# A change to a kernel

A Trainium2 kernel in Tile. Each change is traced through the code before it is run; then its result is given, and at the end why.

## The kernel

This version passes the check below.

~~~python
from contextlib import ExitStack
import concourse.bass as bass
import concourse.tile as tile
from concourse import mybir
from concourse.bass import ds, ts
from concourse.masks import make_identity
from concourse._compat import with_exitstack
F32 = mybir.dt.float32
I32 = mybir.dt.int32
AF = mybir.ActivationFunctionType
ALU = mybir.AluOpType
AX = mybir.AxisListType
P = 128
H = 32
G = 8
R = H // G
D = 128
HALF = D // 2
THETA = 10000.0
MASKED = -3.0e38
LN_EPS = 1e-5
PRIOR_EPS = 1e-12
SCALING = 2.0
@with_exitstack
def postln_layer_kernel(
    ctx: ExitStack,
    tc: tile.TileContext,
    x: bass.AP,
    Wq: bass.AP,
    bq: bass.AP,
    Wk: bass.AP,
    bk: bass.AP,
    Wv: bass.AP,
    bv: bass.AP,
    Wo: bass.AP,
    bo: bass.AP,
    W_base: bass.AP,
    b_base: bass.AP,
    lora_A: bass.AP,
    lora_B: bass.AP,
    router_W: bass.AP,
    router_b: bass.AP,
    domain_prior: bass.AP,
    active: bass.AP,
    rope: bass.AP,
    out: bass.AP,
):
    nc = tc.nc
    B, S, HID = x.shape
    NT = B * S // P
    TPB = S // P
    KC = HID // P
    E_TOT, RK, _ = lora_A.shape
    O = W_base.shape[0]
    OC = O // P
    EA = active.shape[0]
    EAR = EA * RK
    NU = G * B
    BJ = O // P
    BLK = 32
    QB = P // BLK
    UNIT = S // BLK
    VG = 2
    VN = VG * D
    SCALE = 1.0 / float(D) ** 0.5
    xf = x.flatten_outer_dims()
    outf = out.flatten_outer_dims()
    const = ctx.enter_context(tc.tile_pool(name="const", bufs=1))
    wts = ctx.enter_context(tc.tile_pool(name="wts", bufs=2))
    work = ctx.enter_context(tc.tile_pool(name="work", bufs=2))
    small = ctx.enter_context(tc.tile_pool(name="small", bufs=8))
    ps_q = ctx.enter_context(tc.tile_pool(name="ps_q", bufs=2, space=bass.MemoryType.PSUM))
    ps_k = ctx.enter_context(tc.tile_pool(name="ps_k", bufs=1, space=bass.MemoryType.PSUM))
    ps_sc = ctx.enter_context(tc.tile_pool(name="ps_sc", bufs=2, space=bass.MemoryType.PSUM))
    ps_ctx = ctx.enter_context(tc.tile_pool(name="ps_ctx", bufs=2, space=bass.MemoryType.PSUM))
    ps_wo = ctx.enter_context(tc.tile_pool(name="ps_wo", bufs=1, space=bass.MemoryType.PSUM))
    dram = ctx.enter_context(tc.tile_pool(name="dram", bufs=2, space=bass.MemoryType.DRAM))
    x_sb = const.tile([P, NT, HID], F32, name="x_sb")
    xT = const.tile([P, KC, B * S], F32, name="xT")
    rope_sb = const.tile([P, 2, S], F32, name="rope_sb")
    bqkT = const.tile([P, H + G], F32, name="bqkT")
    bv_bc = const.tile([P, G * D], F32, name="bv_bc")
    wbT = const.tile([P, KC, O], F32, name="wbT")
    arT = const.tile([P, KC, EAR + EA], F32, name="arT")
    bmT = const.tile([EAR + 1, O], F32, name="bmT")
    lp_bc = const.tile([P, EA], F32, name="lp_bc")
    ident = const.tile([P, P], F32, name="ident")
    maskw = const.tile([P, S], F32, name="maskw")
    eps_sb = const.tile([P, 1], F32, name="eps_sb")
    zt = [const.tile([P, QB, TPB - 1 + par, QB, BLK], F32, name=f"zt_{par}") for par in range(2)]
    setup_stack = ExitStack()
    setup = setup_stack.enter_context(tc.tile_pool(name="setup", bufs=1))
    wqk = {}
    wos = {}
    wvs = {}
    def load_k(g):
        wk_g = wts.tile([P, KC, D], F32, tag="wk_g", name=f"wk_{g}")
        nc.sync.dma_start(out=wk_g, in_=Wk[:, ts(g, D)].rearrange("(c p) n -> p c n", p=P))
        wqk["k", g] = wk_g
    def load_q(g, pieces=1):
        wq_g = wts.tile([P, KC, R * D], F32, tag="wq_g", name=f"wq_{g}")
        n = R * D // pieces
        for k in range(pieces):
            nc.sync.dma_start(
                out=wq_g[:, :, ts(k, n)],
                in_=Wq[:, g * R * D + k * n : g * R * D + (k + 1) * n].rearrange("(c p) n -> p c n", p=P))
        wqk["q", g] = wq_g
    def load_wo(g):
        wo_g = wts.tile([P, R, HID], F32, tag="wo_g", name=f"wo_{g}")
        nc.sync.dma_start(out=wo_g, in_=Wo[ts(g, R * D), :].rearrange("(r p) n -> p r n", p=P))
        wos[g] = wo_g
    def load_wv(gg):
        wv_g = wts.tile([P, KC, VN], F32, tag="wv_g", name=f"wv_{gg}")
        nc.sync.dma_start(out=wv_g, in_=Wv[:, ts(gg, VN)].rearrange("(c p) n -> p c n", p=P))
        wvs[gg] = wv_g
    def load_x(t, n):
        nc.sync.dma_start(
            out=x_sb[:, t : t + n, :], in_=xf[t * P : (t + n) * P, :].rearrange("(t p) n -> p t n", p=P))
    make_identity(nc, ident)
    nc.gpsimd.memset(maskw, 0.0)
    tri = setup.tile([P, QB, BLK], F32, name="tri")
    nc.gpsimd.memset(tri, 0.0)
    nc.gpsimd.affine_select(
        out=tri, in_=tri, pattern=[[-BLK, QB], [-1, BLK]], compare_op=ALU.is_ge,
        fill=MASKED, base=0, channel_multiplier=1,
    )
    for r in range(QB):
        nc.gpsimd.tensor_copy(maskw[ts(r, BLK), S - BLK :], tri[ts(r, BLK), r, :])
    nc.gpsimd.memset(eps_sb, LN_EPS)
    for z in zt:
        nc.gpsimd.memset(z, 0.0)
    bqk = setup.tile([H + G, D], F32, name="bqk")
    nc.scalar.dma_start(out=bqk[:H, :], in_=bq.rearrange("(h d) -> h d", d=D))
    nc.scalar.dma_start(out=bqk[H:, :], in_=bk.rearrange("(h d) -> h d", d=D))
    for t in range(TPB):
        load_x(t, 1)
    load_q(0, R)
    load_k(0)
    nc.sync.dma_start(out=rope_sb, in_=rope[:, 2:4, :])
    load_wv(0)
    load_x(TPB, 2)
    load_x(TPB + 2, 2)
    nc.sync.dma_start(out=bv_bc, in_=bv.partition_broadcast(P))
    wb_sb = wts.tile([P, OC, HID], F32, tag="wo_g", name="wb_sb")
    nc.sync.dma_start(out=wb_sb, in_=W_base.rearrange("(c p) n -> p c n", p=P))
    bo_bc = setup.tile([P, HID], F32, name="bo_bc")
    nc.sync.dma_start(out=bo_bc, in_=bo.partition_broadcast(P))
    nc.sync.dma_start(out=bmT[EAR : EAR + 1, :], in_=b_base.rearrange("(a n) -> a n", a=1))
    load_wo(0)
    load_q(1)
    load_k(1)
    load_wv(1)
    act_e = setup.tile([EA, 1], I32, name="act_e")
    act_er = setup.tile([EAR, 1], I32, name="act_er")
    act_p = setup.tile([P, EA], I32, name="act_p")
    act2 = active.rearrange("(a o) -> a o", o=1)
    nc.gpsimd.dma_start(out=act_e, in_=act2)
    for a in range(EA):
        nc.gpsimd.dma_start(out=act_er[ts(a, RK), :], in_=active[a : a + 1].partition_broadcast(RK))
    nc.gpsimd.dma_start(out=act_p, in_=active.partition_broadcast(P))
    lane = setup.tile([P, 1], I32, name="lane")
    nc.gpsimd.iota(lane, pattern=[[0, 1]], base=0, channel_multiplier=1)
    a_act = setup.tile([EAR, HID], F32, name="a_act")
    r_act = setup.tile([EA, HID], F32, name="r_act")
    rb_act = setup.tile([EA, 1], F32, name="rb_act")
    pr_act = setup.tile([EA, 1], F32, name="pr_act")
    b_act = setup.tile([P, EA, BJ * RK], F32, name="b_act")
    def gather_experts():
        def non_negative(idx, n, m, name):
            lift = setup.tile([n, m], I32, name=f"lift_{name}")
            nc.vector.tensor_scalar(lift, idx, 0.0, float(E_TOT), ALU.is_lt, ALU.mult)
            full = setup.tile([n, m], I32, name=f"full_{name}")
            nc.vector.tensor_tensor(full, idx, lift, ALU.add)
            return full
        full_e = non_negative(act_e, EA, 1, "e")
        full_er = non_negative(act_er, EAR, 1, "er")
        full_p = non_negative(act_p, P, EA, "p")
        rank = setup.tile([EAR, 1], I32, name="rank")
        nc.vector.tensor_single_scalar(rank, lane[:EAR, :], RK - 1, op=ALU.bitwise_and)
        idx_a = setup.tile([EAR, 1], I32, name="idx_a")
        row_a = setup.tile([EAR, 1], I32, name="row_a")
        nc.vector.tensor_scalar(row_a, full_er, float(RK), None, ALU.mult)
        nc.vector.tensor_tensor(idx_a, row_a, rank, ALU.add)
        row_b = setup.tile([P, EA], I32, name="row_b")
        nc.vector.tensor_scalar(row_b, full_p, float(P), None, ALU.mult)
        idx_b = setup.tile([P, EA], I32, name="idx_b")
        nc.vector.tensor_tensor(idx_b, row_b, lane.to_broadcast([P, EA]), ALU.add)
        def gather(dst, src, idx):
            nc.gpsimd.indirect_dma_start(
                out=dst, out_offset=None, in_=src,
                in_offset=bass.IndirectOffsetOnAxis(ap=idx, axis=0),
            )
        gather(a_act, lora_A.rearrange("e r n -> (e r) n"), idx_a)
        gather(r_act, router_W, full_e)
        gather(rb_act, router_b.rearrange("(e o) -> e o", o=1), full_e)
        gather(pr_act, domain_prior.rearrange("(e o) -> e o", o=1), full_e)
        for a in range(EA):
            gather(b_act[:, a, :], lora_B.rearrange("e (p j) r -> (e p) (j r)", j=BJ), idx_b[:, a : a + 1])
    def transpose_token_tile(dst, src, pool, tag, copy):
        tp = pool.tile([P, KC, P], F32, tag=tag, name="tp")
        for c in range(KC):
            nc.tensor.transpose(tp[:, c, :], src[:, ts(c, P)], ident)
        copy(dst, tp)
    b_jar = setup.tile([P, BJ, EA, RK], F32, name="b_jar")
    def lora_weights(step):
        if step == 0:
            ta = ps_wo.tile([P, KC, EAR], F32, tag="wo", name="ta")
            for c in range(KC):
                nc.tensor.transpose(ta[:, c, :], a_act[:, ts(c, P)], ident[:EAR, :EAR])
            nc.vector.tensor_copy(arT[:, :, :EAR], ta)
            nc.vector.tensor_copy(b_jar, b_act.rearrange("p a (j r) -> p j a r", r=RK))
        elif step == 1:
            tr = ps_wo.tile([P, KC, EA], F32, tag="wo", name="tr")
            for c in range(KC):
                nc.tensor.transpose(tr[:, c, :], r_act[:, ts(c, P)], ident[:EA, :EA])
            nc.vector.tensor_copy(arT[:, :, EAR:], tr)
        else:
            tbm = ps_wo.tile([EAR, BJ, P], F32, tag="wo", name="tbm")
            for j in range(BJ):
                nc.tensor.transpose(tbm[:, j, :], b_jar[:, j, :, :].rearrange("p a r -> p (a r)"), ident)
            nc.vector.tensor_copy(bmT[:EAR, :].rearrange("k (p j) -> k j p", j=BJ), tbm)
    pr = {}
    def prior_weights(step):
        if step == 0:
            pr_eps = setup.tile([EA, 1], F32, name="pr_eps")
            nc.vector.tensor_scalar(pr_eps, pr_act, PRIOR_EPS, None, ALU.add)
            pr["lp"] = setup.tile([EA, 1], F32, name="lp")
            nc.scalar.activation(pr["lp"], pr_eps, AF.Ln)
        elif step == 1:
            lpb = setup.tile([EA, 1], F32, name="lpb")
            nc.vector.tensor_tensor(lpb, pr["lp"], rb_act, ALU.add)
            ones = setup.tile([EA, P], F32, name="ones")
            nc.vector.memset(ones, 1.0)
            pr["rep"] = setup.tile([EA, P], F32, name="lp_rep")
            nc.vector.tensor_scalar(pr["rep"], ones, lpb, None, ALU.mult)
        else:
            pl = ps_wo.tile([P, EA], F32, tag="wo", name="pl")
            nc.tensor.matmul(pl, lhsT=pr["rep"], rhs=ident[:EA, :EA], start=True, stop=True)
            nc.vector.tensor_copy(lp_bc, pl)
    kT = {}
    qT = {}
    v_sb = {}
    ropes = {}
    psq = {}
    sc = {}
    nmax = {}
    ptile = {}
    rden = {}
    db = {}
    pT = {}
    psc = {}
    ctxT = {}
    pwo = {}
    def unit(u):
        return u // B, u % B
    parts = [(u, i) for u in range(NU) for i in ((2, 3, 0, 1) if u == NU - 1 else range(TPB))]
    def v_mm(gg, t, c, pool, tag):
        if c == 0:
            psq["v", gg, t] = pool.tile([P, VN], F32, tag=tag, name="pv")
        nc.tensor.matmul(
            psq["v", gg, t], lhsT=xT[:, c, ts(t, P)], rhs=wvs[gg][:, c, :], start=(c == 0), stop=(c == KC - 1))
    def v_out(gg, t):
        v_sb[gg, t] = work.tile([P, VN], F32, tag=f"v{t}", name=f"v_{gg}_{t}")
        nc.vector.tensor_tensor(v_sb[gg, t], psq["v", gg, t], bv_bc[:, ts(gg, VN)], ALU.add)
    def proj_mm(key, pool, tag, wt, cols, b, c):
        if c == 0:
            psq[key] = pool.tile([P, S], F32, tag=tag, name="pp")
        nc.tensor.matmul(
            psq[key], lhsT=wt[:, c, cols], rhs=xT[:, c, ts(b, S)], start=(c == 0), stop=(c == KC - 1))
    def rope_step(key, bias_col, part, dst):
        ps = psq[key]
        lo, hi = slice(0, HALF), slice(HALF, P)
        b_ap = bqkT[:, bias_col : bias_col + 1]
        if part == 0:
            ropes[key] = (
                work.tile([P, S], F32, tag="rope1", name="t1"),
                work.tile([P, S], F32, tag="rope2", name="t2"),
            )
        t1, t2 = ropes[key]
        if part == 0:
            nc.vector.scalar_tensor_tensor(t1, ps, b_ap, rope_sb[:, 0, :], ALU.add, ALU.mult)
        elif part == 1:
            nc.vector.scalar_tensor_tensor(
                t2[lo, :], ps[hi, :], b_ap[hi, :], rope_sb[hi, 1, :], ALU.add, ALU.mult)
        else:
            nc.vector.scalar_tensor_tensor(
                t2[hi, :], ps[lo, :], b_ap[lo, :], rope_sb[lo, 1, :], ALU.add, ALU.mult)
            nc.gpsimd.tensor_tensor(
                dst, t1[:].rearrange("p (n s) -> p n s", s=BLK), t2[:].rearrange("p (n s) -> p n s", s=BLK), ALU.add)
    def k_mm(u, c):
        g, b = unit(u)
        proj_mm(("k", u), ps_k, "k", wqk["k", g], slice(0, D), b, c)
    def k_rope(u, part):
        if part == 0:
            kT[u] = work.tile([P, UNIT, BLK], F32, tag="kT", name=f"kT_{u}")
        rope_step(("k", u), H + unit(u)[0], part, kT[u])
    def q_mm(h, c):
        u, r = h // R, h % R
        g, b = unit(u)
        proj_mm(("q", h), ps_q, "q", wqk["q", g], slice(r * D, (r + 1) * D), b, c)
    def q_rope(h, part):
        u, r = h // R, h % R
        if r == 0 and part == 0:
            qT[u] = work.tile([P, UNIT, R, BLK], F32, tag="qT", name=f"qT_{u}")
        rope_step(("q", h), unit(u)[0] * R + r, part, qT[u][:, :, r, :])
    def width(s):
        p, n = divmod(s, QB)
        return p, n, (parts[p][1] * QB + n + 1) * BLK
    def score(s):
        p, n, w = width(s)
        u, i = parts[p]
        sc[s] = ps_sc.tile([P, S], F32, tag="sc", name="sc")
        nc.tensor.matmul(
            sc[s][:, :w], lhsT=qT[u][:, i * QB + n].rearrange("p r s -> p (r s)"),
            rhs=kT[u][:].rearrange("p n s -> p (n s)")[:, :w], start=True, stop=True)
    def masked_max(s):
        w = width(s)[2]
        nmax[s] = small.tile([P, 1], F32, tag="nmax", name="nmax")
        nc.vector.tensor_tensor_reduce(
            sc[s][:, :w], sc[s][:, :w], maskw[:, S - w :], -SCALE, -MASKED, ALU.add, ALU.min, nmax[s])
    def exponentials(s):
        w = width(s)[2]
        ptile[s] = work.tile([P, S], F32, tag="p", name=f"p_{s}", bufs=4)
        rden[s] = small.tile([P, 1], F32, tag="den", name="den")
        nc.scalar.activation(
            ptile[s][:, :w], sc[s][:, :w], AF.Exp, bias=nmax[s], scale=-1.0, accum_out=rden[s])
    def reciprocals(s):
        nc.vector.reciprocal(rden[s], rden[s])
    def normalise(s):
        w = width(s)[2]
        nc.scalar.activation(ptile[s][:, :w], ptile[s][:, :w], AF.Copy, scale=rden[s])
    def blocks_transposed(s):
        p, n, w = width(s)
        i = parts[p][1]
        z, last = zt[i % 2], TPB - 2 + i % 2
        if i:
            nc.vector.transpose(
                z[:, :, last - i : last, n, :].rearrange("p q j s -> p j q s"), ptile[s][:, : i * P])
        nc.vector.transpose(z[:, : n + 1, last, n, :], ptile[s][:, i * P : w])
    def blocks_out(p):
        i = parts[p][1]
        z, last = zt[i % 2], TPB - 2 + i % 2
        db[p] = dram.tile([QB, BLK, R, (i + 1) * P], F32, tag=f"db{i}", name=f"db_{p}")
        for r in range(R):
            nc.sync.dma_start(
                out=db[p][:, :, r, :].rearrange("q t x -> t q x"),
                in_=z[ts(r, BLK), :, last - i : last + 1].rearrange("t q j n s -> t q (j n s)"))
    def blocks_in(p):
        i = parts[p][1]
        pT[p] = work.tile([P, R, (TPB - 1 + i % 2) * P], F32, tag=f"pT{i % 2}", name=f"pT_{p}", bufs=1)
        nc.sync.dma_start(out=pT[p][:, :, : (i + 1) * P], in_=db[p][:].rearrange("q t r x -> (q t) r x"))
    def weigh(p, j):
        u, i = parts[p]
        g, b = unit(u)
        if j == 0:
            psc[p] = ps_ctx.tile([P, R, P], F32, tag="ctx", name="pc")
        nc.tensor.matmul(
            psc[p], lhsT=v_sb[g // VG, b * TPB + j][:, ts(g % VG, D)], rhs=pT[p][:, :, ts(j, P)],
            start=(j == 0), stop=(j == i))
    def context_out(p):
        ctxT[p] = work.tile([P, R, P], F32, tag="ctxT", name=f"ctxT_{p}")
        nc.scalar.copy(ctxT[p], psc[p])
    def wo_mm(p, r):
        u, i = parts[p]
        if r == 0:
            pwo[p] = ps_wo.tile([P, HID], F32, tag="wo", name="po")
        nc.tensor.matmul(
            pwo[p], lhsT=ctxT[p][:, r, :], rhs=wos[unit(u)[0]][:, r, :], start=(r == 0), stop=(r == R - 1))
    def wo_out(p):
        u, i = parts[p]
        t = unit(u)[1] * TPB + i
        nc.vector.tensor_tensor(x_sb[:, t, :], pwo[p], x_sb[:, t, :], ALU.add)
    class Norm:
        def __init__(self, pool, n, name):
            self.mv = pool.tile([P, n, 2], F32, name=f"mv_{name}")
            self.rstd = pool.tile([P, n], F32, name=f"rstd_{name}")
            self.pool = pool
        def stats(self, i, src):
            st = self.pool.tile([P, 6], F32, tag="st", name="st", bufs=2)
            nc.vector.bn_stats(st, src)
            nc.vector.bn_aggr(self.mv[:, i, :], st)
        def root(self, lo, hi):
            nc.scalar.activation(self.rstd[:, lo:hi], self.mv[:, lo:hi, 1], AF.Sqrt, bias=eps_sb)
            nc.vector.reciprocal(self.rstd[:, lo:hi], self.rstd[:, lo:hi])
        def apply(self, i, src):
            nc.vector.tensor_scalar(
                src, src, self.mv[:, i, 0:1], self.rstd[:, i : i + 1], ALU.subtract, ALU.mult)
    class Ffn:
        def __init__(self, name, tiles, pool):
            self.name, self.pool, self.n = name, pool, len(tiles)
            self.where = tiles
            self.tiles = [x_sb[:, t, :] for t in tiles]
            self.norm1 = Norm(pool, self.n, f"a{name}")
            self.norm2 = Norm(pool, self.n, f"f{name}")
            self.xT, self.py, self.y = {}, {}, {}
        def own(self, shape, name):
            return self.pool.tile(shape, F32, name=f"{name}_{self.name}")
        def centre(self, i):
            self.norm1.apply(i, self.tiles[i])
        def transpose(self, i, pool, tag):
            self.xT[i] = self.pool.tile([P, KC, P], F32, tag=f"x1T{self.where[i] % TPB}", name=f"x1T_{self.where[i]}")
            transpose_token_tile(self.xT[i], self.tiles[i], pool, tag, nc.scalar.copy)
        def route(self, i):
            if i == 0:
                self.zl = ps_k.tile([P, self.n, EAR + EA], F32, tag="k", name="zl")
            for c in range(KC):
                nc.tensor.matmul(
                    self.zl[:, i, :], lhsT=self.xT[i][:, c, :], rhs=arT[:, c, :],
                    start=(c == 0), stop=(c == KC - 1))
        def logits(self):
            n = self.n
            self.lg = self.own([P, n, EA], "lg")
            lp_all = lp_bc.unsqueeze(1).to_broadcast([P, n, EA])
            nc.vector.tensor_tensor(self.lg, self.zl[:, :, EAR:], lp_all, ALU.add)
            nmx = self.own([P, n], "nmx")
            nc.vector.tensor_reduce(nmx, self.lg, AX.X, ALU.max, negate=True)
            nc.vector.tensor_tensor(
                self.lg, self.lg, nmx.unsqueeze(2).to_broadcast([P, n, EA]), ALU.add)
        def alphas(self):
            n = self.n
            al = self.own([P, n, EA], "al")
            nc.scalar.activation(al, self.lg, AF.Exp)
            sm = self.own([P, n], "sm")
            nc.vector.tensor_reduce(sm, al, AX.X, ALU.add)
            nc.vector.reciprocal(sm, sm)
            nc.vector.tensor_scalar(sm, sm, SCALING, None, ALU.mult)
            nc.vector.tensor_tensor(al, al, sm.unsqueeze(2).to_broadcast([P, n, EA]), ALU.mult)
            self.zs = self.own([P, n, EA, RK], "zs")
            for i in range(n):
                nc.vector.tensor_tensor(
                    self.zs[:, i],
                    self.zl[:, i, :EAR].rearrange("p (a r) -> p a r", r=RK),
                    al[:, i, :].unsqueeze(2).to_broadcast([P, EA, RK]),
                    ALU.mult,
                )
        def low_rank(self):
            self.zT = self.own([EAR + 1, self.n, P], "zT")
            nc.gpsimd.memset(self.zT[EAR:, :, :], 1.0)
            tz = ps_k.tile([EAR, self.n, P], F32, tag="k", name="tz")
            for i in range(self.n):
                nc.tensor.transpose(tz[:, i, :], self.zs[:, i].rearrange("p a r -> p (a r)"), ident)
            nc.vector.tensor_copy(self.zT[:EAR], tz)
        def base(self, i, c, pool, tag):
            if c == 0:
                self.py[i] = pool.tile([P, O], F32, tag=tag, name="py")
            nc.tensor.matmul(
                self.py[i], lhsT=self.xT[i][:, c, :], rhs=wbT[:, c, :], start=(c == 0), stop=False)
        def finish(self, i):
            nc.tensor.matmul(self.py[i], lhsT=self.zT[:, i, :], rhs=bmT, start=False, stop=True)
            t = self.where[i]
            self.y[i] = self.pool.tile([P, O], F32, tag=f"y{t % TPB}", name=f"y_{t}")
            nc.vector.tensor_tensor(self.y[i], self.py[i], self.tiles[i], ALU.add)
            self.norm2.stats(i, self.y[i])
        def store(self, i):
            self.norm2.apply(i, self.y[i])
            nc.sync.dma_start(out=outf[ts(self.where[i], P), :], in_=self.y[i])
    NP = len(parts)
    T_END = QB * NP
    T_BEGIN = -20
    LAG_CTX = 12
    LAG_WO = 16
    extra = {}
    def put(slot, f):
        extra.setdefault(slot, []).append(f)
    copies = (nc.vector.tensor_copy, nc.scalar.copy)
    for t in range(TPB, NT):
        put(T_BEGIN + 8 + t, lambda t=t: transpose_token_tile(
            xT[:, :, ts(t, P)], x_sb[:, t, :], ps_ctx, "ctx", nc.scalar.copy))
    def v_tile(gg, t, pool, tag):
        for c in range(KC):
            v_mm(gg, t, c, pool, tag)
        v_out(gg, t)
    for t in range(NT):
        put((-18 if t < TPB else -15) + 2 * t, lambda t=t: v_tile(0, t, ps_wo, "wo"))
    put(-4, gather_experts)
    for c in range(OC):
        put(c + 1, lambda c=c: transpose_token_tile(wbT[:, :, ts(c, P)], wb_sb[:, c, :], ps_wo, "wo", nc.scalar.copy))
    for k in range(3):
        put(5 + 2 * k, lambda k=k: prior_weights(k))
        put(10 + 2 * k, lambda k=k: lora_weights(k))
    for t in range(NT):
        put(2 + t, lambda t=t: nc.gpsimd.tensor_tensor(x_sb[:, t, :], x_sb[:, t, :], bo_bc, ALU.add))
    for g in range(2, G):
        put(2 * UNIT * (g - 2) + 11, lambda g=g: (load_q(g), load_k(g)))
    put(6, lambda: load_wo(1))
    for g in range(2, G):
        put(2 * UNIT * (g - 2) + 49, lambda g=g: load_wo(g))
    for gg in range(2, G // VG):
        put(4 * UNIT * (gg - 2) + 16, lambda gg=gg: load_wv(gg))
    def slot(T):
        pc, j = divmod(T - LAG_CTX, QB)
        if not 0 <= pc < NP or j > parts[pc][1]:
            pc = None
        if pc is not None:
            weigh(pc, j)
        h, c = divmod(T + 20, QB)
        if 0 <= h < NU * R and c < 2:
            q_mm(h, 2 * c)
            q_mm(h, 2 * c + 1)
        uk, l = divmod(T + UNIT, UNIT)
        if 0 <= uk < NU and l < KC:
            k_mm(uk, l)
        gv, tv = divmod(2 * (uk - 2) + (l >= 11), NT)
        gv += 1
        new_v = 0 < gv < G // VG and l in (7, 8, 11, 12)
        if new_v:
            for c in range(2):
                v_mm(gv, tv, 2 * (l in (8, 12)) + c, ps_k, "k")
        pw, r = divmod(T - LAG_WO, QB)
        if not 0 <= pw < NP or r < 2:
            pw = None
        if pw is not None:
            wo_mm(pw, 2 * (r - 2))
            wo_mm(pw, 2 * (r - 2) + 1)
        if 0 <= T < T_END:
            score(T)
        if 0 <= T - 3 < T_END:
            normalise(T - 3)
        if 0 <= T - 1 < T_END:
            masked_max(T - 1)
            exponentials(T - 1)
        if 0 <= T - 2 < T_END:
            reciprocals(T - 2)
        if 0 <= T - 4 < T_END:
            blocks_transposed(T - 4)
            if (T - 4) % QB == QB - 1:
                blocks_out((T - 4) // QB)
        if T % QB == 1 and 0 <= T // QB - 2 < NP:
            blocks_in(T // QB - 2)
        if pc is not None and j == parts[pc][1]:
            context_out(pc)
        h, c = divmod(T + 18, QB)
        if 0 <= h < NU * R and c < 3:
            q_rope(h, c)
        if 0 <= uk < NU and KC <= l < KC + 3:
            k_rope(uk, l - KC)
        if new_v and l in (8, 12):
            v_out(gv, tv)
        if pw is not None and r == QB - 1:
            wo_out(pw)
        for f in extra.pop(T, ()):
            f()
    ctx.enter_context(tc.manual_schedule())
    for t in range(TPB):
        transpose_token_tile(xT[:, :, ts(t, P)], x_sb[:, t, :], ps_ctx, "ctx", copies[t % 2])
    tb = ps_wo.tile([P, H + G], F32, tag="wo", name="tb")
    nc.tensor.transpose(tb, bqk, ident[: H + G, : H + G])
    nc.vector.tensor_copy(bqkT, tb)
    T_SETUP = 20
    for T in range(T_BEGIN, T_SETUP):
        slot(T)
    setup_stack.close()
    ffn_pool = ctx.enter_context(tc.tile_pool(name="ffn", bufs=1))
    order = [i for u, i in parts if u == NU - 1]
    f0 = Ffn("0", list(range(TPB)), ffn_pool)
    fa = Ffn("1a", [TPB + i for i in order[:2]], ffn_pool)
    fb = Ffn("1b", [TPB + i for i in order[2:]], ffn_pool)
    E = T_END
    for k in range(TPB):
        put(E - 13 + QB * k, lambda k=k: f0.norm1.stats(k, f0.tiles[k]))
    put(E + 1, lambda: f0.norm1.root(0, TPB))
    for k in range(TPB):
        put(E + 1 + k // 2, lambda k=k: f0.centre(k))
        put(E + 3 + k // 2, lambda k=k: f0.transpose(k, ps_q, "q"))
        put(E + 5, lambda k=k: f0.route(k))
    put(E + 5, f0.logits)
    put(E + 6, f0.alphas)
    banks = ((ps_sc, "sc"), (ps_sc, "sc"), (ps_q, "q"), (ps_q, "q"))
    for k in range(TPB):
        for c in range(KC):
            put(E + 6 + 2 * k + c // 2, lambda k=k, c=c: f0.base(k, c, *banks[k]))
    put(E + 9, f0.low_rank)
    for k in range(TPB):
        put(E + 10 + k // 2 + 2 * (k == TPB - 1), lambda k=k: f0.finish(k))
    for k in range(2):
        put(E + 3 + QB * k, lambda k=k: fa.norm1.stats(k, fa.tiles[k]))
        put(E + 11 + QB * k, lambda k=k: fb.norm1.stats(k, fb.tiles[k]))
        put(E + 10, lambda k=k: fa.centre(k))
        put(E + 12, lambda k=k: fa.transpose(k, ps_ctx, "ctx"))
        put(E + 13, lambda k=k: fa.route(k))
    put(E + 9, lambda: fa.norm1.root(0, 2))
    put(E + 14, fa.logits)
    for T in range(T_SETUP, E + QB + LAG_WO - 4):
        slot(T)
    fb.norm1.root(0, 2)
    fa.alphas()
    for k in range(2):
        fb.centre(k)
    for k in range(2):
        for c in range(KC):
            fa.base(k, c, ps_sc, "sc")
    f0.norm2.root(0, TPB)
    for k in range(TPB):
        f0.store(k)
    for k in range(2):
        fb.transpose(k, ps_ctx, "ctx")
    fa.low_rank()
    for k in range(2):
        fb.route(k)
    fb.logits()
    fb.alphas()
    fb.base(0, 0, ps_q, "q")
    for k in range(2):
        fa.finish(k)
    for c in range(1, KC):
        fb.base(0, c, ps_q, "q")
    fa.norm2.root(0, 2)
    for k in range(2):
        fa.store(k)
    fb.low_rank()
    fb.base(1, 0, ps_q, "q")
    fb.finish(0)
    for c in range(1, KC):
        fb.base(1, c, ps_q, "q")
    fb.norm2.root(0, 1)
    fb.store(0)
    fb.finish(1)
    fb.norm2.root(1, 2)
    fb.store(1)
_INS = [
    'L0_attn_hidden_states', 'L0_attn_Wq', 'L0_attn_bq', 'L0_attn_Wk', 'L0_attn_bk', 'L0_attn_Wv',
    'L0_attn_bv', 'L0_attn_Wo', 'L0_attn_bo', 'L0_ffn_W_base', 'L0_ffn_b_base', 'L0_ffn_lora_A',
    'L0_ffn_lora_B', 'L0_ffn_router_W', 'L0_ffn_router_b', 'L0_ffn_domain_prior', 'L0_ffn_active',
]
_OUTS = [((2, 512, 512), 'float32')]
def _rope_tables(S):
    import numpy as np
    half = np.arange(HALF, dtype=np.float32) / np.float32(HALF)
    inv_freq = np.float32(1.0) / np.float32(THETA) ** half
    ang = (np.arange(S, dtype=np.float32)[None, :] * inv_freq[:, None]).astype(np.float32)
    cos = np.cos(ang.astype(np.float64))
    sin = np.sin(ang.astype(np.float64))
    c = np.concatenate([cos, cos])
    s = np.concatenate([sin, -sin])
    q = 1.0 / np.sqrt(D)
    return np.ascontiguousarray(np.stack([c * q, s * q, c, s], axis=1).astype(np.float32))
def kernel(**inputs):
    import numpy as _np
    import concourse.bacc as _bacc
    import concourse.tile as _tile
    from concourse import mybir as _mybir
    from concourse.bass_utils import run_bass_kernel_spmd as _run
    nc = _bacc.Bacc("TRN2", target_bir_lowering=False, num_devices=1)
    arrays, args = {}, []
    given = [(name, _np.ascontiguousarray(inputs[name])) for name in _INS]
    given.append(("rope_tables", _rope_tables(_OUTS[0][0][1])))
    for name, a in given:
        arrays[f"in_{name}_dram"] = a
        args.append(nc.dram_tensor(f"in_{name}_dram", a.shape, _mybir.dt.from_np(a.dtype), kind="ExternalInput").ap())
    for i, (shape, dtype) in enumerate(_OUTS):
        dt = _mybir.dt.from_np(_np.dtype(dtype))
        args.append(nc.dram_tensor(f"out_{i}_dram", shape, dt, kind="ExternalOutput").ap())
    with _tile.TileContext(nc) as tc:
        postln_layer_kernel(tc, *args)
    r = _run(nc, [arrays], core_ids=[0])
    got = tuple(r.results[0][f"out_{i}_dram"] for i in range(len(_OUTS)))
    return got[0]
~~~

## The check

Each version is built for the chip and then run in the instruction-level simulator with its race detector on. The run must end, and the outputs must be finite and agree with the reference within bounds. A version can fail by a data race, a semaphore race, a deadlock, NaN or inf, wrong values, a read of memory that it has not written, or a refusal by the build. The simulator fills memory that was never written with NaN and refuses most reads of bytes that still belong to an earlier tile. Tile gives a tile its slot at its first write; tiles of one tag take their slots in the order in which the code first writes them, while other ready work may be reordered; a deadlock over slots is found when the kernel is built.

## Change 1, to the kernel above

~~~diff
--- before.py
+++ after.py
@@ -66,21 +66,19 @@
     xf = x.flatten_outer_dims()
     outf = out.flatten_outer_dims()
     const = ctx.enter_context(tc.tile_pool(name="const", bufs=1))
-    wts = ctx.enter_context(tc.tile_pool(name="wts", bufs=2))
+    wow = ctx.enter_context(tc.tile_pool(name="wow", bufs=2))
     work = ctx.enter_context(tc.tile_pool(name="work", bufs=2))
     small = ctx.enter_context(tc.tile_pool(name="small", bufs=8))
-    ps_q = ctx.enter_context(tc.tile_pool(name="ps_q", bufs=2, space=bass.MemoryType.PSUM))
+    ps_q = ctx.enter_context(tc.tile_pool(name="ps_q", bufs=1, space=bass.MemoryType.PSUM))
     ps_k = ctx.enter_context(tc.tile_pool(name="ps_k", bufs=1, space=bass.MemoryType.PSUM))
     ps_sc = ctx.enter_context(tc.tile_pool(name="ps_sc", bufs=2, space=bass.MemoryType.PSUM))
     ps_ctx = ctx.enter_context(tc.tile_pool(name="ps_ctx", bufs=2, space=bass.MemoryType.PSUM))
     ps_wo = ctx.enter_context(tc.tile_pool(name="ps_wo", bufs=1, space=bass.MemoryType.PSUM))
     dram = ctx.enter_context(tc.tile_pool(name="dram", bufs=2, space=bass.MemoryType.DRAM))
     x_sb = const.tile([P, NT, HID], F32, name="x_sb")
-    xT = const.tile([P, KC, B * S], F32, name="xT")
     rope_sb = const.tile([P, 2, S], F32, name="rope_sb")
     bqkT = const.tile([P, H + G], F32, name="bqkT")
     bv_bc = const.tile([P, G * D], F32, name="bv_bc")
-    wbT = const.tile([P, KC, O], F32, name="wbT")
     arT = const.tile([P, KC, EAR + EA], F32, name="arT")
     bmT = const.tile([EAR + 1, O], F32, name="bmT")
     lp_bc = const.tile([P, EA], F32, name="lp_bc")
@@ -88,6 +86,11 @@
     maskw = const.tile([P, S], F32, name="maskw")
     eps_sb = const.tile([P, 1], F32, name="eps_sb")
     zt = [const.tile([P, QB, TPB - 1 + par, QB, BLK], F32, name=f"zt_{par}") for par in range(2)]
+    proj_stack = ExitStack()
+    proj = proj_stack.enter_context(tc.tile_pool(name="proj", bufs=1))
+    wts = proj_stack.enter_context(tc.tile_pool(name="wts", bufs=2))
+    xT = proj.tile([P, KC, B * S], F32, name="xT")
+    xs = proj.tile([P, B, 4, KC // 2, S // 2], F32, name="xs")
     setup_stack = ExitStack()
     setup = setup_stack.enter_context(tc.tile_pool(name="setup", bufs=1))
     wqk = {}
@@ -106,11 +109,11 @@
                 in_=Wq[:, g * R * D + k * n : g * R * D + (k + 1) * n].rearrange("(c p) n -> p c n", p=P))
         wqk["q", g] = wq_g
     def load_wo(g):
-        wo_g = wts.tile([P, R, HID], F32, tag="wo_g", name=f"wo_{g}")
+        wo_g = wow.tile([P, R, HID], F32, tag="wo_g", name=f"wo_{g}")
         nc.sync.dma_start(out=wo_g, in_=Wo[ts(g, R * D), :].rearrange("(r p) n -> p r n", p=P))
         wos[g] = wo_g
     def load_wv(gg):
-        wv_g = wts.tile([P, KC, VN], F32, tag="wv_g", name=f"wv_{gg}")
+        wv_g = wts.tile([P, KC, VN], F32, tag="wv_g", name=f"wv_{gg}", bufs=1)
         nc.sync.dma_start(out=wv_g, in_=Wv[:, ts(gg, VN)].rearrange("(c p) n -> p c n", p=P))
         wvs[gg] = wv_g
     def load_x(t, n):
@@ -134,22 +137,19 @@
     nc.scalar.dma_start(out=bqk[H:, :], in_=bk.rearrange("(h d) -> h d", d=D))
     for t in range(TPB):
         load_x(t, 1)
-    load_q(0, R)
     load_k(0)
+    load_q(0, 2)
+    load_wv(0)
     nc.sync.dma_start(out=rope_sb, in_=rope[:, 2:4, :])
-    load_wv(0)
     load_x(TPB, 2)
     load_x(TPB + 2, 2)
     nc.sync.dma_start(out=bv_bc, in_=bv.partition_broadcast(P))
-    wb_sb = wts.tile([P, OC, HID], F32, tag="wo_g", name="wb_sb")
-    nc.sync.dma_start(out=wb_sb, in_=W_base.rearrange("(c p) n -> p c n", p=P))
     bo_bc = setup.tile([P, HID], F32, name="bo_bc")
     nc.sync.dma_start(out=bo_bc, in_=bo.partition_broadcast(P))
     nc.sync.dma_start(out=bmT[EAR : EAR + 1, :], in_=b_base.rearrange("(a n) -> a n", a=1))
     load_wo(0)
     load_q(1)
     load_k(1)
-    load_wv(1)
     act_e = setup.tile([EA, 1], I32, name="act_e")
     act_er = setup.tile([EAR, 1], I32, name="act_er")
     act_p = setup.tile([P, EA], I32, name="act_p")
@@ -260,7 +260,7 @@
         nc.tensor.matmul(
             psq["v", gg, t], lhsT=xT[:, c, ts(t, P)], rhs=wvs[gg][:, c, :], start=(c == 0), stop=(c == KC - 1))
     def v_out(gg, t):
-        v_sb[gg, t] = work.tile([P, VN], F32, tag=f"v{t}", name=f"v_{gg}_{t}")
+        v_sb[gg, t] = work.tile([P, VN], F32, tag="v", name=f"v_{gg}_{t}", bufs=11)
         nc.vector.tensor_tensor(v_sb[gg, t], psq["v", gg, t], bv_bc[:, ts(gg, VN)], ALU.add)
     def proj_mm(key, pool, tag, wt, cols, b, c):
         if c == 0:
@@ -268,23 +268,20 @@
         nc.tensor.matmul(
             psq[key], lhsT=wt[:, c, cols], rhs=xT[:, c, ts(b, S)], start=(c == 0), stop=(c == KC - 1))
     def rope_step(key, bias_col, part, dst):
-        ps = psq[key]
+        q = psq[key]
         lo, hi = slice(0, HALF), slice(HALF, P)
         b_ap = bqkT[:, bias_col : bias_col + 1]
         if part == 0:
-            ropes[key] = (
-                work.tile([P, S], F32, tag="rope1", name="t1"),
-                work.tile([P, S], F32, tag="rope2", name="t2"),
-            )
+            ropes[key] = wts.tile([P, S], F32, tag="t1", name="t1"), wts.tile([P, S], F32, tag="t2", name="t2")
         t1, t2 = ropes[key]
         if part == 0:
-            nc.vector.scalar_tensor_tensor(t1, ps, b_ap, rope_sb[:, 0, :], ALU.add, ALU.mult)
+            nc.vector.scalar_tensor_tensor(t1, q, b_ap, rope_sb[:, 0, :], ALU.add, ALU.mult)
         elif part == 1:
             nc.vector.scalar_tensor_tensor(
-                t2[lo, :], ps[hi, :], b_ap[hi, :], rope_sb[hi, 1, :], ALU.add, ALU.mult)
+                t2[lo, :], q[hi, :], b_ap[hi, :], rope_sb[hi, 1, :], ALU.add, ALU.mult)
         else:
             nc.vector.scalar_tensor_tensor(
-                t2[hi, :], ps[lo, :], b_ap[lo, :], rope_sb[lo, 1, :], ALU.add, ALU.mult)
+                t2[hi, :], q[lo, :], b_ap[lo, :], rope_sb[lo, 1, :], ALU.add, ALU.mult)
             nc.gpsimd.tensor_tensor(
                 dst, t1[:].rearrange("p (n s) -> p n s", s=BLK), t2[:].rearrange("p (n s) -> p n s", s=BLK), ALU.add)
     def k_mm(u, c):
@@ -294,15 +291,71 @@
         if part == 0:
             kT[u] = work.tile([P, UNIT, BLK], F32, tag="kT", name=f"kT_{u}")
         rope_step(("k", u), H + unit(u)[0], part, kT[u])
-    def q_mm(h, c):
-        u, r = h // R, h % R
+    CH = KC // 2
+    TH = S // 2
+    ws = {}
+    halves = {}
+    def x_sums(b):
+        bl = [[xT[:, CH * k : CH * (k + 1), b * S + a * TH : b * S + (a + 1) * TH] for a in range(2)] for k in range(2)]
+        t1, t2, t3, t4 = (xs[:, b, k] for k in range(4))
+        nc.vector.tensor_tensor(t1, bl[0][1], bl[0][0], ALU.subtract)
+        nc.vector.tensor_tensor(t2, bl[1][1], t1, ALU.subtract)
+        nc.vector.tensor_tensor(t3, bl[1][1], bl[0][1], ALU.subtract)
+        nc.vector.tensor_tensor(t4, bl[1][0], t2, ALU.subtract)
+    def w_block(g, k, head, c_half):
+        return wqk["q", g][:, CH * c_half : CH * (c_half + 1), ts(2 * k + head, D)]
+    def w_sums(g, k):
+        w = ws[g, k] = proj.tile([P, 4, CH, D], F32, tag=f"ws{k}", name=f"ws_{g}_{k}")
+        a11, a12, a21, a22 = (w_block(g, k, h, c) for h in range(2) for c in range(2))
+        nc.gpsimd.tensor_tensor(w[:, 0], a21, a22, ALU.add)
+        nc.gpsimd.tensor_tensor(w[:, 1], w[:, 0], a11, ALU.subtract)
+        nc.gpsimd.tensor_tensor(w[:, 2], a11, a21, ALU.subtract)
+        nc.gpsimd.tensor_tensor(w[:, 3], a12, w[:, 1], ALU.subtract)
+    def product(ps, wt, xt, start):
+        for c in range(CH):
+            nc.tensor.matmul(
+                ps, lhsT=wt[:, c, :], rhs=xt[:, c, :], start=start and c == 0, stop=c == CH - 1,
+                skip_group_check=True)
+    def q_products(u, k, step):
         g, b = unit(u)
-        proj_mm(("q", h), ps_q, "q", wqk["q", g], slice(r * D, (r + 1) * D), b, c)
-    def q_rope(h, part):
-        u, r = h // R, h % R
-        if r == 0 and part == 0:
+        key = u, k
+        w = ws[g, k]
+        x1, x2 = (xT[:, CH * c : CH * (c + 1), ts(b, S)] for c in range(2))
+        if step == 0:
+            halves[key] = {n: ps_q.tile([P, TH], F32, tag=n, name=n) for n in ("qx", "qy")}
+            product(halves[key]["qx"], w_block(g, k, 0, 0), x1[:, :, :TH], True)
+        elif step == 6:
+            halves[key]["qz"] = ps_wo.tile([P, TH], F32, tag="wo", name="qz")
+            product(halves[key]["qz"], w_block(g, k, 0, 1), x2[:, :, :TH], True)
+        elif step == 1:
+            product(halves[key]["qy"], w[:, 0], xs[:, b, 0], True)
+        elif step == 2:
+            product(halves[key]["qx"], w[:, 1], xs[:, b, 1], False)
+        elif step == 3:
+            product(halves[key]["qx"], w[:, 2], xs[:, b, 2], False)
+        elif step == 4:
+            product(halves[key]["qx"], w_block(g, k, 1, 1), xs[:, b, 3], False)
+        else:
+            product(halves[key]["qy"], w[:, 3], x2[:, :, TH:], False)
+    def q_copy(u, k, name):
+        part = halves[u, k][name] = proj.tile([P, TH], F32, tag=name, name=name)
+        nc.scalar.copy(part, halves[u, k]["qx"])
+    def q_sum(u, k, step):
+        key = u, k
+        z = halves[key]
+        if step == 0:
+            psq["q", u, 2 * k] = proj.tile([P, S], F32, tag="raw0", name="q0", bufs=2)
+            nc.vector.tensor_tensor(psq["q", u, 2 * k][:, :TH], z["qz"], z["p1"], ALU.add)
+        elif step == 2:
+            psq["q", u, 2 * k + 1] = proj.tile([P, S], F32, tag="raw1", name="q1")
+            nc.vector.tensor_tensor(psq["q", u, 2 * k + 1][:, TH:], z["qy"], z["u3"], ALU.add)
+            nc.scalar.copy(psq["q", u, 2 * k + 1][:, :TH], z["qx"])
+        else:
+            nc.vector.tensor_tensor(psq["q", u, 2 * k][:, TH:], z["qy"], z["u2"], ALU.add)
+    def q_rope(u, r, part):
+        if r == 1 and part == 0:
             qT[u] = work.tile([P, UNIT, R, BLK], F32, tag="qT", name=f"qT_{u}")
-        rope_step(("q", h), unit(u)[0] * R + r, part, qT[u][:, :, r, :])
+        rope_step(("q", u, r), unit(u)[0] * R + r, part, qT[u][:, :, r, :])
     def width(s):
         p, n = divmod(s, QB)
         return p, n, (parts[p][1] * QB + n + 1) * BLK
@@ -456,7 +509,7 @@
             nc.sync.dma_start(out=outf[ts(self.where[i], P), :], in_=self.y[i])
     NP = len(parts)
     T_END = QB * NP
-    T_BEGIN = -20
+    T_BEGIN = -24
     LAG_CTX = 12
     LAG_WO = 16
     extra = {}
@@ -464,45 +517,52 @@
         extra.setdefault(slot, []).append(f)
     copies = (nc.vector.tensor_copy, nc.scalar.copy)
     for t in range(TPB, NT):
-        put(T_BEGIN + 8 + t, lambda t=t: transpose_token_tile(
+        put(T_BEGIN + 3 + t, lambda t=t: transpose_token_tile(
             xT[:, :, ts(t, P)], x_sb[:, t, :], ps_ctx, "ctx", nc.scalar.copy))
+    put(T_BEGIN + 11, lambda: x_sums(1))
     def v_tile(gg, t, pool, tag):
         for c in range(KC):
             v_mm(gg, t, c, pool, tag)
         v_out(gg, t)
-    for t in range(NT):
-        put((-18 if t < TPB else -15) + 2 * t, lambda t=t: v_tile(0, t, ps_wo, "wo"))
+    for t in range(TPB):
+        put(T_BEGIN + 1 + 2 * t, lambda t=t: v_tile(0, t, ps_wo, "wo"))
+        put(T_BEGIN + 11 + 2 * t, lambda t=t: v_tile(0, TPB + t, ps_wo, "wo"))
+        if t < 3:
+            put(1 + 4 * t, lambda t=t: v_tile(1, t, ps_wo, "wo"))
+    put(-5, lambda: load_wv(1))
     put(-4, gather_experts)
-    for c in range(OC):
-        put(c + 1, lambda c=c: transpose_token_tile(wbT[:, :, ts(c, P)], wb_sb[:, c, :], ps_wo, "wo", nc.scalar.copy))
     for k in range(3):
         put(5 + 2 * k, lambda k=k: prior_weights(k))
-        put(10 + 2 * k, lambda k=k: lora_weights(k))
+        put(12 + 2 * k, lambda k=k: lora_weights(k))
     for t in range(NT):
         put(2 + t, lambda t=t: nc.gpsimd.tensor_tensor(x_sb[:, t, :], x_sb[:, t, :], bo_bc, ALU.add))
+    for g in range(1, G):
+        for k in range(R // 2):
+            put(2 * UNIT * (g - 1) + 8 * k, lambda g=g, k=k: w_sums(g, k))
     for g in range(2, G):
-        put(2 * UNIT * (g - 2) + 11, lambda g=g: (load_q(g), load_k(g)))
+        put(2 * UNIT * (g - 2) + 7, lambda g=g: (load_q(g), load_k(g)))
     put(6, lambda: load_wo(1))
     for g in range(2, G):
         put(2 * UNIT * (g - 2) + 49, lambda g=g: load_wo(g))
     for gg in range(2, G // VG):
-        put(4 * UNIT * (gg - 2) + 16, lambda gg=gg: load_wv(gg))
+        put(4 * UNIT * (gg - 1) + 30, lambda gg=gg: load_wv(gg))
     def slot(T):
         pc, j = divmod(T - LAG_CTX, QB)
         if not 0 <= pc < NP or j > parts[pc][1]:
             pc = None
         if pc is not None:
             weigh(pc, j)
-        h, c = divmod(T + 20, QB)
-        if 0 <= h < NU * R and c < 2:
-            q_mm(h, 2 * c)
-            q_mm(h, 2 * c + 1)
+        uq, step = divmod(T + 24, UNIT)
+        kq, step = divmod(step, 8)
+        now = 0 <= uq < NU
+        if now and step in (0, 1, 2, 4, 5, 6):
+            q_products(uq, kq, (0, 1, 2, None, 3, 4, 5)[step])
         uk, l = divmod(T + UNIT, UNIT)
-        if 0 <= uk < NU and l < KC:
+        if 0 < uk < NU and l < KC:
             k_mm(uk, l)
-        gv, tv = divmod(2 * (uk - 2) + (l >= 11), NT)
+        gv, tv = divmod(2 * (uk - 3) + (l >= 11), NT)
         gv += 1
-        new_v = 0 < gv < G // VG and l in (7, 8, 11, 12)
+        new_v = 0 < gv < G // VG and l in (7, 8, 11, 12) and (gv > 1 or tv >= 3)
         if new_v:
             for c in range(2):
                 v_mm(gv, tv, 2 * (l in (8, 12)) + c, ps_k, "k")
@@ -514,6 +574,8 @@
             wo_mm(pw, 2 * (r - 2) + 1)
         if 0 <= T < T_END:
             score(T)
+        if now and step == 0:
+            q_products(uq, kq, 6)
         if 0 <= T - 3 < T_END:
             normalise(T - 3)
         if 0 <= T - 1 < T_END:
@@ -529,9 +591,14 @@
             blocks_in(T // QB - 2)
         if pc is not None and j == parts[pc][1]:
             context_out(pc)
-        h, c = divmod(T + 18, QB)
-        if 0 <= h < NU * R and c < 3:
-            q_rope(h, c)
+        if now and step in (0, 2, 4):
+            q_copy(uq, kq, ("p1", "u2", "u3")[step // 2])
+        if now and step in (1, 5, 7):
+            q_sum(uq, kq, step // 2)
+        ur, sr = divmod(T + 24 - 6, UNIT)
+        kr, sr = divmod(sr, 8)
+        if 0 <= ur < NU and sr < 6:
+            q_rope(ur, 2 * kr + (sr < 3), sr % 3)
         if 0 <= uk < NU and KC <= l < KC + 3:
             k_rope(uk, l - KC)
         if new_v and l in (8, 12):
@@ -543,29 +610,43 @@
     ctx.enter_context(tc.manual_schedule())
     for t in range(TPB):
         transpose_token_tile(xT[:, :, ts(t, P)], x_sb[:, t, :], ps_ctx, "ctx", copies[t % 2])
+    x_sums(0)
     tb = ps_wo.tile([P, H + G], F32, tag="wo", name="tb")
     nc.tensor.transpose(tb, bqk, ident[: H + G, : H + G])
     nc.vector.tensor_copy(bqkT, tb)
+    for k in range(R // 2):
+        w_sums(0, k)
+    for c in range(KC):
+        k_mm(0, c)
     T_SETUP = 20
     for T in range(T_BEGIN, T_SETUP):
         slot(T)
     setup_stack.close()
+    T_PROJ = UNIT * NU - 3
+    for T in range(T_SETUP, T_PROJ):
+        slot(T)
+    proj_stack.close()
     ffn_pool = ctx.enter_context(tc.tile_pool(name="ffn", bufs=1))
+    wb_sb = ffn_pool.tile([P, OC, HID], F32, name="wb_sb")
+    nc.sync.dma_start(out=wb_sb, in_=W_base.rearrange("(c p) n -> p c n", p=P))
+    wbT = ffn_pool.tile([P, KC, O], F32, name="wbT")
     order = [i for u, i in parts if u == NU - 1]
     f0 = Ffn("0", list(range(TPB)), ffn_pool)
     fa = Ffn("1a", [TPB + i for i in order[:2]], ffn_pool)
     fb = Ffn("1b", [TPB + i for i in order[2:]], ffn_pool)
     E = T_END
+    for c in range(OC):
+        put(T_PROJ + 2 + c, lambda c=c: transpose_token_tile(wbT[:, :, ts(c, P)], wb_sb[:, c, :], ps_k, "k", nc.scalar.copy))
     for k in range(TPB):
         put(E - 13 + QB * k, lambda k=k: f0.norm1.stats(k, f0.tiles[k]))
     put(E + 1, lambda: f0.norm1.root(0, TPB))
     for k in range(TPB):
         put(E + 1 + k // 2, lambda k=k: f0.centre(k))
-        put(E + 3 + k // 2, lambda k=k: f0.transpose(k, ps_q, "q"))
+        put(E + 3 + k // 2, lambda k=k: f0.transpose(k, ps_q, ("qx", "qy")[k % 2]))
         put(E + 5, lambda k=k: f0.route(k))
     put(E + 5, f0.logits)
     put(E + 6, f0.alphas)
-    banks = ((ps_sc, "sc"), (ps_sc, "sc"), (ps_q, "q"), (ps_q, "q"))
+    banks = ((ps_sc, "sc"), (ps_sc, "sc"), (ps_q, "qx"), (ps_q, "qy"))
     for k in range(TPB):
         for c in range(KC):
             put(E + 6 + 2 * k + c // 2, lambda k=k, c=c: f0.base(k, c, *banks[k]))
@@ -580,7 +661,7 @@
         put(E + 13, lambda k=k: fa.route(k))
     put(E + 9, lambda: fa.norm1.root(0, 2))
     put(E + 14, fa.logits)
-    for T in range(T_SETUP, E + QB + LAG_WO - 4):
+    for T in range(T_PROJ, E + QB + LAG_WO - 4):
         slot(T)
     fb.norm1.root(0, 2)
     fa.alphas()
@@ -599,19 +680,19 @@
         fb.route(k)
     fb.logits()
     fb.alphas()
-    fb.base(0, 0, ps_q, "q")
+    fb.base(0, 0, ps_q, "qx")
     for k in range(2):
         fa.finish(k)
     for c in range(1, KC):
-        fb.base(0, c, ps_q, "q")
+        fb.base(0, c, ps_q, "qx")
     fa.norm2.root(0, 2)
     for k in range(2):
         fa.store(k)
     fb.low_rank()
-    fb.base(1, 0, ps_q, "q")
+    fb.base(1, 0, ps_q, "qy")
     fb.finish(0)
     for c in range(1, KC):
-        fb.base(1, c, ps_q, "q")
+        fb.base(1, c, ps_q, "qy")
     fb.norm2.root(0, 1)
     fb.store(0)
     fb.finish(1)
~~~

### Trace

1. Hunks in order.
 - Pools: `wts` moves into a new `proj_stack`, `wow` takes `wo_g`, and `ps_q` goes to bufs=1.
 - `xT` moves to `proj`, `xs` is new, and `wbT` leaves `const`.
 - Loads: `wv_g` gets bufs=1, `load_q(0, 2)` is used, and `wb_sb` and `load_wv(1)` move later.
 - `v_out`: one tag "v" with bufs=11.
 - Rope: `t1`/`t2` move to `wts`, and q is read from SBUF.
 - q projection: `x_sums`, `w_sums`, `q_products`, `q_copy`, `q_sum`, with banks "qx", "qy" and `qz` in "wo".
 - Slots: `T_BEGIN=-24`, with new `put` times for v, weights and lora.
 - Tail: slots are split at `T_PROJ`, `proj_stack` closes there, `ffn_pool` opens afterwards, and "q" becomes "qx"/"qy".

2. Sizes. B=2 and S=HID=512 give NT=8, TPB=4, KC=4, NU=16, UNIT=16, NP=64, T_END=256. PSUM banks: qx 1, qy 1, k 1, sc 2, ctx 2, wo 1, which is 8 of 8.

3. Is the seven-product algebra right? `a11..a22` run over head then c half. S1=a21+a22, S2=S1-a11, S3=a11-a21, S4=a12-S2. T1=b12-b11, T2=b22-T1, T3=b22-b12, and `t4`=b21-T2, the negated fourth term. `qx` takes a11·b11, then +S2·T2, then +S3·T3, then +a22·t4, ending as head 1 left. `qy` takes S1·T1, then S4·b22. `u2`+`qy` gives head 0 right, and `u3`+early `qy` gives head 1 right. Steps 0, 2 and 4 copy `p1`, `u2`, `u3`; step 5 sums `u3` before step 6 adds to `qy`; step 7 uses `u2`. Only the first product in each bank has `start`; `qx` and `qy` have separate banks, so no first-matmul clear reaches another group's bits, which the Trainium skill's PSUM page says would corrupt it silently. The algebra closes.

4. Rope operands. `t2[lo, :], q[hi, :], b_ap[hi, :], rope_sb[hi, 1, :]`: both SBUF inputs start at partition 64, so the different-quadrant hazard on the skill's VectorE page does not arise. `w_sums` on GpSimd uses only SBUF.

5. Ring of "v". Batch 0 takes 8 slots and `v_tile(1, t)` at slots 1, 5, 9 takes 3, making 11. (1,3) needs (0,0), last weighed at 32+12+12=56; its `v_out` is at slot 60. (2,3) needs (1,0), last read at 120; its matmuls start at 123. `load_wv(1)` at -5 follows the last `v_tile(0, 7)` at -7; `load_wv(2)` at 94 follows `v_out(1, 7)` at 92. This closes.

6. q buffers. For unit u, products run at 16u-24 to 16u-10 and ropes at 16u-18 to 16u-5; scores start at 16u. `raw1` is written at relative slot 5, read at 6-8, and rewritten at 13. `raw0` with two slots is written at 1 and 9, and read at 9-11 and 17-19. `qT[u]` is first written at 16u-16, after the last score of unit u-2 at 16u-17. `w_sums(1, 0)` at slot 0 follows the last use at -2; `load_q(2)` at 7 follows the last `wqk["q", 0]` use at 5. This closes.

7. Does `qz` collide on the single "wo" bank? It is written at T≡0 mod 8 and read by `q_sum` at T≡1; `wo_mm` opens at T≡2 mod 4. The v extras sit on odd slots, after `q_sum`. One exception exists: `put(12 + 2 * k, lambda k=k: lora_weights(k))` puts k=2 at slot 16, where uq=2, kq=1, step=0. There `qz` is written, then `tbm` asks for the same bank while `q_sum` belongs to slot 17. In strict per-engine order VectorE would hold the `tbm` copy ahead of that `q_sum`, which is a cycle. The check states that other ready work may be reordered, and `q_sum` needs only `qz`, `p1` and a free `raw0` slot, all available. Tile can therefore issue it first. This is a possible deadlock, not a certain one, because the printed lines do not define `manual_schedule()`.

8. SBUF at the tightest moment, taking EA·RK=32 and EA=4 (inputs not printed). `const` 44320, `wow` 16384, `work` 58368, `small` 512, `proj` 50176, `wts` 32768, `setup` 9856 bytes, total 212384. The usable SBUF is about 212,800 bytes (about 208 KiB on the skill's SBUF page). It fits by about 400 bytes under those values; a larger rank could overrun it, which the print does not settle.

9. The split tail. `T_PROJ = UNIT * NU - 3` is 16·16-3 = 253. The loop `for T in range(T_SETUP, T_PROJ): slot(T)` runs slots 20 to 252, and each slot ends with `for f in extra.pop(T, ()): f()`. Only afterwards are `ffn_pool` and `f0` created and their `put` calls made.

10. Are any of those puts dated before 253? `put(E - 13 + QB * k, lambda k=k: f0.norm1.stats(k, f0.tiles[k]))` with E=256 gives 243, 247, 251 and 255 for k=0 to 3. Slots 243, 247 and 251 have already been run and popped. The second loop begins `for T in range(T_PROJ, E + QB + LAG_WO - 4)`, at 253. The callbacks for k=0, 1, 2 stay in `extra` and are never called; only k=3 at 255 runs. No later line calls `f0.norm1.stats`.

11. What reads those statistics? `put(E + 1, lambda: f0.norm1.root(0, TPB))` at 257 reads `self.mv[:, lo:hi, 1]` for indices 0 to 3. `mv_a0` is `[P, 4, 2]`, and its only writer is `bn_aggr(self.mv[:, i, :], st)`. Indices 0, 1 and 2 have no writer. The tile is a fresh one in `ffn_pool`, opened after `proj_stack.close()`, so its bytes are either unwritten or last held by a `proj` or `wts` tile. `centre(k)` for tokens 0 to 2 also reads them.

12. Remaining tail. `wbT` transposes at 255-258 on ps_k follow the last K and V uses and precede `f0.route` at 261. The other FFN puts are dated E+1 or later; `fa.norm1.stats` starts at E+3=259. The qx/qy tail tiles alternate in order. These close.

13. Forecast. The dropped statistics are certain on every schedule: the activation in `root` should be stopped reading mv entries that no instruction wrote, before any NaN or wrong output matters. The slot-16 cycle on "wo" would be met earlier, at build, but only if ready VectorE work is not moved past the waiting copy; it ranks second as a possibility. Space stays a minor risk.

Verdict before the run: it reads memory that it has not written, or goes out of bounds (chance of passing: 4 in 100).

### Result

The version deadlocked.

~~~text
DeadlockException: Deadlock detected!
Tile tbm_841 (needed by I-842, InstMatmult from kernel.py::220) is waiting for a slot of tag 'wo' of pool 'ps_wo' (bufs=1); all of that tag's slots are held by qz_825.
If the tiles on a line above must be live at the same time, raise bufs= for their tag or give some of them another tag.
  line 734, in kernel: with _tile.TileContext(nc) as tc:
~~~

## Trying a fix

Step 7 found it: tbm_841 is the k=2 `lora_weights` at slot 16, and qz_825 holds the one "wo" buffer until slot 17's `q_sum`. An odd start for `lora_weights` cures it. The same misdating in steps 9 to 11 needs `T_PROJ` no later than 243.

~~~diff
--- before.py
+++ after.py
@@ -534,5 +534,5 @@
     for k in range(3):
         put(5 + 2 * k, lambda k=k: prior_weights(k))
-        put(12 + 2 * k, lambda k=k: lora_weights(k))
+        put(13 + 2 * k, lambda k=k: lora_weights(k))
     for t in range(NT):
         put(2 + t, lambda t=t: nc.gpsimd.tensor_tensor(x_sb[:, t, :], x_sb[:, t, :], bo_bc, ALU.add))
@@ -623,5 +623,5 @@
         slot(T)
     setup_stack.close()
-    T_PROJ = UNIT * NU - 3
+    T_PROJ = UNIT * NU - 13
     for T in range(T_SETUP, T_PROJ):
         slot(T)
~~~

`lora_weights` now falls at 13, 15 and 17; slot 17's `q_sum` precedes the extras, and `wo_mm` first opens at 18. With `T_PROJ` at 243 the statistics at 243, 247 and 251 run. The last rope using `proj` or `wts` is at 235, and the `wbT` transposes at 245 to 248 find "k" idle. Peak space stays near 212384 of about 212,800 bytes under the assumed sizes; that and numerical bounds are the remaining risks. Chance of passing: 86 in 100.

The patched version passed the check.

The run confirms both hunks together: the build completes and the outputs agree with the reference; the patched version was not run on a chip. The patch cures the fault by moving `lora_weights` off the slot where `qz` is live, with no order added beyond the new slots and no part of the change given up. The `T_PROJ` hunk was not run alone. With `T_PROJ` left at 253, dating the first three `f0.norm1.stats` calls from 253 to 256, before `root` reads them at 257, is another place to mend the second fault; it was not run.

## Why change 1 failed

A tile that finds every slot of its tag held must not, by its own wait, hold back the last readers of all the holders. The rule comes from the message and from the written order that `tc.manual_schedule()` evidently keeps: the `tbm` transposes wait for the slot of `qz`, the `tbm` copy waits for them, and that copy stands before `q_sum` on VectorE.

A first write placed before the holder's last read is not by itself a deadlock. In the versions that pass, `fa.transpose(1)` at slot E + 12 first writes tag `x1T3` on ScalarE, while `f0.base(3, 2)` and `f0.base(3, 3)` read its holder only at E + 13. Those matmuls on TensorE do not wait for that copy, so the slot comes free. Before the change slots 10, 12 and 14 were safe because "wo" held no `qz`.

The second rule comes from `extra.pop(T, ())`: a callback put on a slot that the loop has passed is never called. Before the change the loop that covers 243 to 251 ran after the puts.

On a chip. The build stops while the instructions are being ordered, so no program exists and nothing reaches a chip.

The trace in hindsight. Step 7 found the right slot, tiles and cycle, then reduced it to a possibility: "Tile can therefore issue it first." It assumed that a reader written later may pass the waiting copy. The printed `ctx.enter_context(tc.manual_schedule())`, and an order of calls in which `tbm` precedes `q_sum`, were the reason to treat the cycle as real.

Step 13 then ranked a run-time fault above a build-time one. Even as a possibility, the cycle deserved more weight, since a build that stops leaves nothing to run.

Steps 9 to 11 are sound on the code, but no run shows that fault alone: the first build stopped before it, and the patched version moves `T_PROJ` to 243, in time for the first `f0.norm1.stats` call and after the last `q_rope` at 235. Step 8's sums recount correctly, with each small tile padded to 32 bytes per partition.

To carry over. When a new tile joins a tag whose slots can all be held in a manually scheduled kernel, list by slot every first write of that tag with its holder's last read, extras included. Where the first write stands before that read in written order, ask whether the read waits for that write, through data or through the order of its engine; if it does, and no other slot of the tag can come free, it is a deadlock.
